# Last batch's epilogue: one output tile shared by column halves between VectorE and ScalarE plus GpSimd, with the order of the final normalisation steps rearranged

A Trainium2 kernel in raw Bass, reviewed for correctness before it was run.

## The reference

~~~python
import numpy as np
import jax
import jax.numpy as jnp
def _softmax(x, axis=-1):
    return jax.nn.softmax(x, axis=axis)
def _gelu(x):
    return jax.nn.gelu(x, approximate=True)
def _silu(x):
    return jax.nn.silu(x)
def _sigmoid(x):
    return jax.nn.sigmoid(x)
def _layernorm(x, axis=-1, eps=1e-05):
    m = jnp.mean(x, axis=axis, keepdims=True)
    v = jnp.var(x, axis=axis, keepdims=True)
    return (x - m) / jnp.sqrt(v + eps)
def _scatter_add(tgt, idx, src, axis=0):
    return tgt.at[idx].add(src)
def _segment_sum(src, seg, n):
    return jax.ops.segment_sum(src, seg, n)
kernel_name = 'mk_cond_seq_d1_seqx_r4_b5667f'
def setup_inputs(seed: int=0):
    np.random.seed(seed)
    _w = jnp.asarray
    def _rec_inputs():
        import jax
        import jax.numpy as jnp
        _rk = jax.random.key(seed)
        x = -1.528e-05 + 0.9999 * jax.random.normal(jax.random.fold_in(_rk, 1), (4, 512, 512), jnp.float32)
        _lenS = 512 - jax.random.randint(jax.random.fold_in(_rk, 7), (4,), 0, max(1, 512 // 4) + 1, jnp.int32)
        _lenS2 = 512 - jax.random.randint(jax.random.fold_in(_rk, 8), (4,), 0, max(1, 512 // 4) + 1, jnp.int32)
        itok_B_1_2 = jax.random.randint(jax.random.fold_in(_rk, 11), (4,), 1, 3, jnp.int32)
        return (x, itok_B_1_2)
    x, itok_B_1_2 = _rec_inputs()
    def _L0_cond_setup():
        import jax, jax.numpy as jnp
        import numpy as np
        B, S, H = (8, 512, 512)
        BN = 256
        E = 3
        LN_EPS = 1e-05
        key = jax.random.key(seed)
        ks = jax.random.split(key, 8)
        stream = jax.random.randint(ks[0], (B,), 0, E, dtype=jnp.int32)
        hidden_states = jax.random.normal(ks[1], (B, S, H), dtype=jnp.float32)
        W_down = jax.random.normal(ks[2], (E, H, BN), dtype=jnp.float32) * 0.02
        b_down = jnp.zeros((E, BN), dtype=jnp.float32)
        W_up = jax.random.normal(ks[3], (E, BN, H), dtype=jnp.float32) * 0.02
        b_up = jnp.zeros((E, H), dtype=jnp.float32)
        ln_w = jnp.ones((E, H), dtype=jnp.float32)
        ln_b = jnp.zeros((E, H), dtype=jnp.float32)
        return {'stream': stream, 'hidden_states': hidden_states, 'W_down': W_down, 'b_down': b_down, 'W_up': W_up, 'b_up': b_up, 'ln_w': ln_w, 'ln_b': ln_b}
    _L0_cond_all = _L0_cond_setup()
    _L0_cond_in = {k: v for k, v in _L0_cond_all.items() if k in ('W_down', 'b_down', 'W_up', 'b_up', 'ln_w', 'ln_b')}
    del _L0_cond_all
    return {'x': x, 'itok_B_1_2': itok_B_1_2, 'L0_cond_W_down': _L0_cond_in['W_down'], 'L0_cond_b_down': _L0_cond_in['b_down'], 'L0_cond_W_up': _L0_cond_in['W_up'], 'L0_cond_b_up': _L0_cond_in['b_up'], 'L0_cond_ln_w': _L0_cond_in['ln_w'], 'L0_cond_ln_b': _L0_cond_in['ln_b']}
def reference(x, itok_B_1_2, L0_cond_W_down, L0_cond_b_down, L0_cond_W_up, L0_cond_b_up, L0_cond_ln_w, L0_cond_ln_b):
    import jax
    import jax.numpy as jnp
    def _L0_cond_ref(stream, hidden_states, W_down, b_down, W_up, b_up, ln_w, ln_b):
        import jax, jax.numpy as jnp
        import numpy as np
        B, S, H = (8, 512, 512)
        BN = 256
        E = 3
        LN_EPS = 1e-05
        Wd = W_down[stream]
        bd = b_down[stream]
        Wu = W_up[stream]
        bu = b_up[stream]
        g = ln_w[stream]
        b = ln_b[stream]
        residual = hidden_states
        h = jnp.einsum('bsh,bhk->bsk', hidden_states, Wd) + bd[:, None, :]
        h = jax.nn.gelu(h, approximate=False)
        h = jnp.einsum('bsk,bkh->bsh', h, Wu) + bu[:, None, :]
        h = residual + h
        mean = jnp.mean(h, axis=-1, keepdims=True)
        var = jnp.mean(jnp.square(h - mean), axis=-1, keepdims=True)
        h = (h - mean) * jax.lax.rsqrt(var + LN_EPS)
        return h * g[:, None, :] + b[:, None, :]
    x = _L0_cond_ref(itok_B_1_2, x, L0_cond_W_down, L0_cond_b_down, L0_cond_W_up, L0_cond_b_up, L0_cond_ln_w, L0_cond_ln_b)
    return x
_drawn_inputs = setup_inputs
def setup_inputs(seed=0):
    import zlib
    import numpy as np
    out = dict(_drawn_inputs(seed))
    spreads = {'L0_cond_b_down': (0.0, 0.416),
     'L0_cond_b_up': (0.0, 0.1),
     'L0_cond_ln_w': (1.0, 0.2),
     'L0_cond_ln_b': (0.0, 0.1)}
    factors = {}
    for name, (base, spread) in spreads.items():
        noise = np.random.default_rng([zlib.crc32(name.encode()), seed]).standard_normal(out[name].shape)
        drawn = base * np.exp(spread * noise) if base else spread * noise
        out[name] = jnp.asarray(drawn.astype(out[name].dtype))
    for name, factor in factors.items():
        out[name] = (out[name] * factor).astype(out[name].dtype)
    return out
~~~

## The kernel before

This version passed the check below.

~~~python
from contextlib import ExitStack
import concourse.bass as bass
from concourse import mybir
F32 = mybir.dt.float32
F32R = mybir.dt.float32r
ACT = mybir.ActivationFunctionType
ALU = mybir.AluOpType
P = 128
WARM_UP_PRODUCTS = 12
EPS = 1e-5
DMA = 16
BIAS_PAD = 64
def conditional_adapter_kernel(
    nc: bass.Bass,
    x_cols: bass.AP,
    expert_of_batch: bass.AP,
    weights: bass.AP,
    ln_rows: bass.AP,
    out: bass.AP,
):
    B, _, _, HALF, S = x_cols.shape
    KT = 2 * HALF
    H = KT * P
    BN = (weights.shape[2] - BIAS_PAD) // (2 * KT * P) * P
    JT = BN // P
    TT = S // P
    BIAS0 = KT * BN
    WD_END = BIAS0 + 8
    WU0 = BIAS0 + BIAS_PAD
    WROW = WU0 + JT * H
    assert WROW == weights.shape[2] and JT + KT <= 8
    assert (B, KT, JT, TT) == (4, 4, 2, 4) and H <= 512 and S <= 512
    out_rows = out.rearrange("b (p t) h -> b p t h", t=TT)
    LAST = B - 1
    with ExitStack() as ctx:
        def sb(name, shape, dt=F32):
            return ctx.enter_context(nc.sbuf_tensor(name, shape, dt, align_bytes=64))
        def sem(name):
            return ctx.enter_context(nc.semaphore(name))
        x_raw = sb("x_raw", [P, B, KT, S])
        w_raw = sb("w_raw", [P, B, WROW])
        ln_gb = sb("ln_gb", [P, B, 2, H])
        x_res = sb("x_res", [P, 2, KT, S])
        x_hi = sb("x_hi", [P, 2, KT, S], F32R)
        x_lo = sb("x_lo", [P, 2, KT, S], F32R)
        wd_hi = sb("wd_hi", [P, 2, KT, BN], F32R)
        wd_lo = sb("wd_lo", [P, 2, KT, BN], F32R)
        wu_hi = sb("wu_hi", [P, 2, JT, H], F32R)
        wu_lo = sb("wu_lo", [P, 2, JT, H], F32R)
        hid_hi = sb("hid_hi", [P, 2, JT, S], F32R)
        hid_lo = sb("hid_lo", [P, 2, JT, S], F32R)
        result = sb("result", [P, 2, TT, H])
        stats = sb("stats", [P, 2, TT, 6])
        mean_var = sb("mean_var", [P, 2, TT, 2])
        var_eps = sb("var_eps", [P, 2, TT])
        rstd = sb("rstd", [P, 2, TT])
        minus_half = sb("minus_half", [P, TT])
        ident = sb("ident", [P, P])
        hid_ps = ctx.enter_context(nc.psum_tensor("hid_ps", [P, 2, JT, S], F32))
        y_ps = ctx.enter_context(nc.psum_tensor("y_ps", [P, TT, H], F32))
        def raw_wd(b, k0, k1):
            return w_raw[:, b, k0 * BN:k1 * BN].rearrange("q (k n) -> q k n", n=BN)
        def raw_wu(b, j0, j1):
            return w_raw[:, b, WU0 + j0 * H:WU0 + j1 * H].rearrange("q (j n) -> q j n", n=H)
        def bias_down(b, j):
            return w_raw[:, b, BIAS0 + j:BIAS0 + j + 1]
        def bias_up(b, k):
            return w_raw[:, b, BIAS0 + JT + k:BIAS0 + JT + k + 1]
        x_in = [[sem(f"x_in{b}{c}") for c in range(2)] for b in range(B)]
        first_wd_in = [sem(f"first_wd_in{c}") for c in range(2)]
        wd_in = [first_wd_in[1]] + [sem(f"wd_in{b}") for b in range(1, B)]
        wu_in = [sem(f"wu_in{b}") for b in range(B)]
        ln_in = [sem(f"ln_in{b}") for b in range(B)]
        stored = [[sem(f"stored{b}{c}") for c in range(2)] for b in range(LAST)]
        stored_last = [sem(f"stored_last{t}") for t in range(TT)]
        ident_zero = sem("ident_zero")
        ident_done = sem("ident_done")
        half_done = sem("half_done")
        first_wd_lo_done = sem("first_wd_lo_done")
        wd_lo_done = sem("wd_lo_done")
        wu_lo_done = sem("wu_lo_done")
        x_lo_done = sem("x_lo_done")
        rstd_done = sem("rstd_done")
        shifted = sem("shifted")
        first_wd_hi_done = sem("first_wd_hi_done")
        wd_hi_done = sem("wd_hi_done")
        wu_hi_done = sem("wu_hi_done")
        x_hi_done = sem("x_hi_done")
        x_res_done = sem("x_res_done")
        hid_hi_done = sem("hid_hi_done")
        hid_done = sem("hid_done")
        scaled = sem("scaled")
        early_x_hi_done = sem("early_x_hi_done")
        early_x_lo_done = sem("early_x_lo_done")
        hid_lo_done = sem("hid_lo_done")
        stats_done = sem("stats_done")
        mean_done = sem("mean_done")
        var_done = sem("var_done")
        centred = sem("centred")
        norm_done = sem("norm_done")
        last_norm_done = sem("last_norm_done")
        hid_ps_done = sem("hid_ps_done")
        res_placed = sem("res_placed")
        y_done = sem("y_done")
        EARLY = KT + HALF
        def psum_of_half(half):
            return LAST % 2 if half == 0 else 1 - LAST % 2
        def half_tokens(half):
            return slice(half * S // 2, (half + 1) * S // 2)
        SHARED_T = 1
        LAST_ON_DVE = [t for t in range(TT) if t != SHARED_T]
        block = ctx.enter_context(nc.Block())
        @block.sync
        def _(sp):
            expert = [sp.value_load(expert_of_batch[0:1, 0:1], min_val=0, max_val=weights.shape[0] - 1)]
            def row_of(b):
                return weights[bass.ds(expert[b], 1), :, :].rearrange("e q n -> (e q) n")
            def load_x(b, c):
                ks = slice(HALF * c, HALF * (c + 1))
                sp.dma_start(x_raw[:, b, ks, :], x_cols[b, c]).then_inc(x_in[b][c], DMA)
            def load_wd(b):
                sp.dma_start(w_raw[:, b, 0:WD_END], row_of(b)[:, 0:WD_END]).then_inc(wd_in[b], DMA)
            def load_wu(b):
                sp.dma_start(w_raw[:, b, WU0:WROW], row_of(b)[:, WU0:WROW]).then_inc(wu_in[b], DMA)
            def load_ln(b):
                sp.dma_start(ln_gb[:, b, :, :].rearrange("q a h -> q (a h)"),
                             ln_rows[bass.ds(expert[b], 1), :].to_broadcast([P, 2 * H])).then_inc(ln_in[b], DMA)
            def store(b):
                for c in range(2):
                    ts = slice(2 * c, 2 * c + 2)
                    sp.wait_ge(norm_done, TT * b + 2 * c + 2)
                    sp.dma_start(out_rows[b, :, ts, :], result[:, b % 2, ts, :]).then_inc(stored[b][c], DMA)
            sp.dma_start(w_raw[:, 0, 0:HALF * BN], row_of(0)[:, 0:HALF * BN]).then_inc(first_wd_in[0], DMA)
            sp.dma_start(w_raw[:, 0, HALF * BN:WD_END], row_of(0)[:, HALF * BN:WD_END]).then_inc(first_wd_in[1], DMA)
            load_wu(0)
            load_x(1, 0)
            load_x(1, 1)
            _, others = nc.values_load_multi_w_load_instructions(
                expert_of_batch[0:1, 1:B], engines=(mybir.EngineType.SP,), min_val=0, max_val=weights.shape[0] - 1)
            expert.extend(others)
            for b in range(1, B):
                if b > 1:
                    load_x(b, 0)
                    load_x(b, 1)
                load_wd(b)
                load_wu(b)
                load_ln(b - 1)
            load_ln(LAST)
            for b in range(LAST):
                store(b)
            for t in range(TT):
                if t == SHARED_T:
                    sp.wait_ge(shifted, 1)
                else:
                    sp.wait_ge(last_norm_done, LAST_ON_DVE.index(t) + 1)
                sp.dma_start(out_rows[LAST, :, t, :], result[:, LAST % 2, t, :]).then_inc(stored_last[t], DMA)
            for b in range(LAST):
                for c in range(2):
                    sp.wait_ge(stored[b][c], DMA)
            for t in range(TT):
                sp.wait_ge(stored_last[t], DMA)
        @block.gpsimd
        def _(pool):
            def lo_x(b, k):
                pool.wait_ge(x_hi_done, 2 * (b - 1) + k // HALF)
                nc.gpsimd.tensor_tensor(x_lo[:, b % 2, k, :], x_raw[:, b, k, :], x_hi[:, b % 2, k, :].bitcast(F32),
                                        ALU.subtract).then_inc(x_lo_done, 1)
            def lo_wd(b, c):
                pool.wait_ge(wd_hi_done, b)
                p, k0, k1 = b % 2, HALF * c, HALF * (c + 1)
                nc.gpsimd.tensor_tensor(wd_lo[:, p, k0:k1, :], raw_wd(b, k0, k1), wd_hi[:, p, k0:k1, :].bitcast(F32),
                                        ALU.subtract).then_inc(wd_lo_done, 1)
            def lo_wu(b, j):
                pool.wait_ge(wu_hi_done, b + 1)
                nc.gpsimd.tensor_tensor(wu_lo[:, b % 2, j, :], raw_wu(b, j, j + 1)[:, 0, :],
                                        wu_hi[:, b % 2, j, :].bitcast(F32), ALU.subtract).then_inc(wu_lo_done, 1)
            def inverse_std(b, t0, t1):
                pool.wait_ge(var_done, TT * b + t1)
                nc.gpsimd.tensor_tensor(rstd[:, b % 2, t0:t1], var_eps[:, b % 2, t0:t1], minus_half[:, t0:t1],
                                        ALU.pow).then_inc(rstd_done, t1 - t0)
            nc.gpsimd.memset(ident[:], 0.0).then_inc(ident_zero, 1)
            nc.gpsimd.memset(minus_half[:], -0.5).then_inc(half_done, 1)
            pool.wait_ge(ident_zero, 1)
            nc.gpsimd.affine_select(out=ident[:], in_=ident[:], compare_op=ALU.not_equal, fill=1.0, base=0,
                                    pattern=[[-1, P]], channel_multiplier=1).then_inc(ident_done, 1)
            pool.wait_ge(half_done, 1)
            pool.wait_ge(first_wd_hi_done, 1)
            nc.gpsimd.tensor_tensor(wd_lo[:, 0, :, P:BN], raw_wd(0, 0, KT)[:, :, P:BN],
                                    wd_hi[:, 0, :, P:BN].bitcast(F32), ALU.subtract).then_inc(first_wd_lo_done, 1)
            for b in range(B):
                for j in range(JT):
                    lo_wu(b, j)
                if b < LAST:
                    if b:
                        lo_x(b + 1, 0)
                        lo_x(b + 1, 1)
                    if b:
                        lo_wd(b + 1, 0)
                    lo_x(b + 1, 2)
                    lo_x(b + 1, 3)
                    if not b:
                        lo_wd(b + 1, 0)
                    lo_wd(b + 1, 1)
                    inverse_std(b, 0, 2)
                    inverse_std(b, 2, TT)
            for t in range(3):
                inverse_std(LAST, t, t + 1)
            pool.wait_ge(scaled, 1)
            nc.gpsimd.tensor_tensor(result[:, LAST % 2, SHARED_T, :], result[:, LAST % 2, SHARED_T, :],
                                    ln_gb[:, LAST, 1, :], ALU.add).then_inc(shifted, 1)
            inverse_std(LAST, 3, TT)
        @block.scalar
        def _(act):
            def hi_x(b, c):
                p, ks = b % 2, slice(HALF * c, HALF * (c + 1))
                act.wait_ge(x_in[b][c], DMA)
                if b >= 2 and c == 0:
                    act.wait_ge(hid_ps_done, JT * (b - 1))
                nc.scalar.activation(x_hi[:, p, ks, :], x_raw[:, b, ks, :], ACT.Copy).then_inc(x_hi_done, 1)
            def hi_wd(b):
                act.wait_ge(wd_in[b], DMA)
                nc.scalar.activation(wd_hi[:, b % 2, :, :], raw_wd(b, 0, KT), ACT.Copy).then_inc(wd_hi_done, 1)
            def hi_wu(b):
                act.wait_ge(wu_in[b], DMA)
                if b >= 2:
                    act.wait_ge(y_done, TT * (b - 1))
                nc.scalar.activation(wu_hi[:, b % 2, :, :], raw_wu(b, 0, JT), ACT.Copy).then_inc(wu_hi_done, 1)
            def residual(b):
                act.wait_ge(wd_in[b], DMA)
                if b >= 2:
                    act.wait_ge(res_placed, TT * (b - 1))
                for k in range(KT):
                    act.wait_ge(x_in[b][k // HALF], DMA)
                    nc.scalar.activation(x_res[:, b % 2, k, :], x_raw[:, b, k, :], ACT.Identity,
                                         bias=bias_up(b, k)).then_inc(x_res_done, 1)
            def gelu(b, j):
                p = b % 2
                act.wait_ge(hid_ps_done, JT * b + j + 1)
                nc.scalar.activation(hid_hi[:, p, j, :], hid_ps[:, p, j, :], ACT.Gelu,
                                     bias=bias_down(b, j)).then_inc(hid_hi_done, 1)
                nc.scalar.activation(hid_ps[:, p, j, :], hid_ps[:, p, j, :], ACT.Gelu,
                                     bias=bias_down(b, j)).then_inc(hid_done, 1)
            def gelu_half(half, j):
                p, q, tokens = LAST % 2, psum_of_half(half), half_tokens(half)
                act.wait_ge(hid_ps_done, JT * (LAST + half) + j + 1)
                nc.scalar.activation(hid_hi[:, p, j, tokens], hid_ps[:, q, j, 0:S // 2], ACT.Gelu,
                                     bias=bias_down(LAST, j)).then_inc(hid_hi_done, 1)
                nc.scalar.activation(hid_ps[:, q, j, 0:S // 2], hid_ps[:, q, j, 0:S // 2], ACT.Gelu,
                                     bias=bias_down(LAST, j)).then_inc(hid_done, 1)
            for c in range(2):
                act.dma_start(x_raw[:, 0, HALF * c:HALF * (c + 1), :], x_cols[0, c]).then_inc(x_in[0][c], DMA)
            nc.scalar.preload_act_table(ACT.Gelu)
            for c in range(2):
                act.wait_ge(first_wd_in[c], DMA)
            nc.scalar.activation(wd_hi[:, 0, :, P:BN], raw_wd(0, 0, KT)[:, :, P:BN],
                                 ACT.Copy).then_inc(first_wd_hi_done, 1)
            residual(0)
            hi_wu(0)
            gelu(0, 0)
            gelu(0, 1)
            hi_x(1, 1)
            hi_wd(1)
            for b in range(1, B):
                hi_wu(b)
                residual(b)
                if b < LAST:
                    hi_x(b + 1, 0)
                    hi_wd(b + 1)
                    gelu(b, 0)
                    gelu(b, 1)
                    hi_x(b + 1, 1)
            for half in range(2):
                for j in range(JT):
                    gelu_half(half, j)
            act.wait_ge(rstd_done, TT * LAST + SHARED_T + 1)
            act.wait_ge(centred, TT * LAST + SHARED_T + 1)
            nc.scalar.activation(result[:, LAST % 2, SHARED_T, :], y_ps[:, SHARED_T, :], ACT.Copy,
                                 scale=rstd[:, LAST % 2, SHARED_T:SHARED_T + 1]).then_inc(scaled, 1)
        @block.vector
        def _(dve):
            def split_x(b, k):
                p, n = b % 2, KT * b + k + 1
                dve.wait_ge(x_in[b][k // HALF], DMA)
                nc.vector.tensor_copy(x_hi[:, p, k, :], x_raw[:, b, k, :]).then_inc(early_x_hi_done, 1)
                dve.wait_ge(early_x_hi_done, n)
                nc.vector.tensor_tensor(x_lo[:, p, k, :], x_raw[:, b, k, :], x_hi[:, p, k, :].bitcast(F32),
                                        ALU.subtract).then_inc(early_x_lo_done, 1)
            def lo_hidden(b, j):
                p = b % 2
                dve.wait_ge(hid_done, JT * b + j + 1)
                nc.vector.tensor_tensor(hid_lo[:, p, j, :], hid_ps[:, p, j, :], hid_hi[:, p, j, :].bitcast(F32),
                                        ALU.subtract).then_inc(hid_lo_done, 1)
            def lo_hidden_half(half, j):
                p, q, tokens = LAST % 2, psum_of_half(half), half_tokens(half)
                dve.wait_ge(hid_done, JT * (LAST + half) + j + 1)
                nc.vector.tensor_tensor(hid_lo[:, p, j, tokens], hid_ps[:, q, j, 0:S // 2],
                                        hid_hi[:, p, j, tokens].bitcast(F32), ALU.subtract).then_inc(hid_lo_done, 1)
            def tile_stats(b, t):
                dve.wait_ge(y_done, TT * b + t + 1)
                nc.vector.bn_stats(stats[:, b % 2, t, :], y_ps[:, t, :]).then_inc(stats_done, 1)
            def moments(b, t):
                dve.wait_ge(stats_done, TT * b + t + 1)
                nc.vector.bn_aggr(mean_var[:, b % 2, t, :], stats[:, b % 2, t, :]).then_inc(mean_done, 1)
            def shift_var(b, t0, t1):
                dve.wait_ge(mean_done, TT * b + t1)
                nc.vector.tensor_scalar(var_eps[:, b % 2, t0:t1], mean_var[:, b % 2, t0:t1, 1], EPS, None,
                                        ALU.add).then_inc(var_done, t1 - t0)
            def centre(b, t):
                p = b % 2
                dve.wait_ge(mean_done, TT * b + t + 1)
                if t == 0:
                    dve.wait_ge(ln_in[b], DMA)
                nc.vector.scalar_tensor_tensor(out=y_ps[:, t, :], in0=y_ps[:, t, :], scalar=mean_var[:, p, t, 0:1],
                                               in1=ln_gb[:, b, 0, :], op0=ALU.subtract,
                                               op1=ALU.mult).then_inc(centred, 1)
            def finish(b, t):
                p, n = b % 2, TT * b + t + 1
                dve.wait_ge(rstd_done, n)
                dve.wait_ge(centred, n)
                if b >= 2:
                    dve.wait_ge(stored[b - 2][t // 2], DMA)
                nc.vector.scalar_tensor_tensor(out=result[:, p, t, :], in0=y_ps[:, t, :], scalar=rstd[:, p, t:t + 1],
                                               in1=ln_gb[:, b, 1, :], op0=ALU.mult, op1=ALU.add).then_inc(
                                                   last_norm_done if b == LAST else norm_done, 1)
            for k in range(KT):
                split_x(0, k)
            split_x(1, 0)
            for j in range(JT):
                lo_hidden(0, j)
            split_x(1, 1)
            for b in range(LAST):
                for t in range(0, TT, 2):
                    tile_stats(b, t)
                    tile_stats(b, t + 1)
                    moments(b, t)
                    moments(b, t + 1)
                    shift_var(b, t, t + 2)
                    centre(b, t)
                    centre(b, t + 1)
                if b + 1 < LAST:
                    finish(b, 0)
                    finish(b, 1)
                    lo_hidden(b + 1, 0)
                    finish(b, 2)
                    finish(b, 3)
                    lo_hidden(b + 1, 1)
                else:
                    finish(b, 0)
                    lo_hidden_half(0, 0)
                    finish(b, 1)
                    lo_hidden_half(0, 1)
                    finish(b, 2)
                    lo_hidden_half(1, 0)
                    finish(b, 3)
            for t in range(TT):
                tile_stats(LAST, t)
                moments(LAST, t)
                shift_var(LAST, t, t + 1)
                centre(LAST, t)
                if t in LAST_ON_DVE:
                    finish(LAST, t)
                if t == 0:
                    lo_hidden_half(1, 1)
        @block.tensor
        def _(pe):
            def warm_up():
                pe.wait_ge(ident_done, 1)
                for _ in range(WARM_UP_PRODUCTS):
                    nc.tensor.matmul(y_ps[:, 0, 0:P], ident[:], ident[:], start=True, stop=True)
            def down_whole(j):
                for k in range(KT):
                    if k % HALF == 0:
                        pe.wait_ge(x_in[0][k // HALF], DMA)
                        pe.wait_ge(first_wd_in[k // HALF], DMA)
                    last = nc.tensor.matmul(hid_ps[:, 0, j, :], raw_wd(0, k, k + 1)[:, 0, j * P:(j + 1) * P],
                                            x_raw[:, 0, k, :], start=(k == 0), stop=(k == KT - 1))
                last.then_inc(hid_ps_done, 1)
            def x_hi_ready(b, k):
                if KT * b + k < EARLY:
                    pe.wait_ge(early_x_hi_done, KT * b + k + 1)
                else:
                    pe.wait_ge(x_hi_done, 2 * (b - 1) + k // HALF)
            def x_lo_ready(b, k):
                if KT * b + k < EARLY:
                    pe.wait_ge(early_x_lo_done, KT * b + k + 1)
                else:
                    pe.wait_ge(x_lo_done, KT * (b - 1) + k + 1 - HALF)
            def wd_hi_ready(b):
                if b == 0:
                    pe.wait_ge(first_wd_hi_done, 1)
                else:
                    pe.wait_ge(wd_hi_done, b)
            def wd_lo_ready(b, k):
                if b == 0:
                    pe.wait_ge(first_wd_lo_done, 1)
                else:
                    pe.wait_ge(wd_lo_done, 2 * (b - 1) + k // HALF + 1)
            def down(b, j, first):
                p = b % 2
                cols = slice(j * P, (j + 1) * P)
                for k in range(KT):
                    if first:
                        wd_hi_ready(b)
                        x_hi_ready(b, k)
                    nc.tensor.matmul(hid_ps[:, p, j, :], wd_hi[:, p, k, cols], x_hi[:, p, k, :],
                                     start=(k == 0), stop=False)
                    if first:
                        x_lo_ready(b, k)
                    nc.tensor.matmul(hid_ps[:, p, j, :], wd_hi[:, p, k, cols], x_lo[:, p, k, :],
                                     start=False, stop=False)
                    if first:
                        wd_lo_ready(b, k)
                    last = nc.tensor.matmul(hid_ps[:, p, j, :], wd_lo[:, p, k, cols], x_hi[:, p, k, :],
                                            start=False, stop=(k == KT - 1))
                last.then_inc(hid_ps_done, 1)
            def down_half(half, j):
                b, p, q = LAST, LAST % 2, psum_of_half(half)
                cols = slice(j * P, (j + 1) * P)
                tokens = half_tokens(half)
                for k in range(KT):
                    if (half, j) == (0, 0):
                        wd_hi_ready(b)
                        x_hi_ready(b, k)
                    nc.tensor.matmul(hid_ps[:, q, j, 0:S // 2], wd_hi[:, p, k, cols], x_hi[:, p, k, tokens],
                                     start=(k == 0), stop=False)
                    if (half, j) == (0, 0):
                        x_lo_ready(b, k)
                    nc.tensor.matmul(hid_ps[:, q, j, 0:S // 2], wd_hi[:, p, k, cols], x_lo[:, p, k, tokens],
                                     start=False, stop=False)
                    if (half, j) == (0, 0):
                        wd_lo_ready(b, k)
                    last = nc.tensor.matmul(hid_ps[:, q, j, 0:S // 2], wd_lo[:, p, k, cols], x_hi[:, p, k, tokens],
                                            start=False, stop=(k == KT - 1))
                last.then_inc(hid_ps_done, 1)
            def place_residual(b, t):
                pe.wait_ge(x_res_done, KT * (b + 1))
                if b:
                    pe.wait_ge(norm_done, TT * (b - 1) + t + 1)
                for k in range(KT):
                    last = nc.tensor.matmul(y_ps[:, t, k * P:(k + 1) * P], x_res[:, b % 2, k, t * P:(t + 1) * P],
                                            ident[:], start=(k == 0), stop=False, is_transpose=True,
                                            skip_group_check=True)
                last.then_inc(res_placed, 1)
            def up(b, t, j):
                p = b % 2
                rows = slice(t * P, (t + 1) * P)
                n = JT * b + j + 1
                if b == LAST and t >= 2:
                    n += JT
                if t == 0 or (t == 2 and b == LAST):
                    pe.wait_ge(hid_hi_done, n)
                    pe.wait_ge(wu_hi_done, b + 1)
                    pe.wait_ge(wu_lo_done, JT * b + j + 1)
                nc.tensor.matmul(y_ps[:, t, :], hid_hi[:, p, j, rows], wu_hi[:, p, j, :],
                                 start=False, stop=False, skip_group_check=True)
                nc.tensor.matmul(y_ps[:, t, :], hid_hi[:, p, j, rows], wu_lo[:, p, j, :],
                                 start=False, stop=False, skip_group_check=True)
                if t == 0 or (t == 2 and b == LAST):
                    pe.wait_ge(hid_lo_done, n)
                last = nc.tensor.matmul(y_ps[:, t, :], hid_lo[:, p, j, rows], wu_hi[:, p, j, :],
                                        start=False, stop=(j == JT - 1), skip_group_check=True)
                if j == JT - 1:
                    last.then_inc(y_done, 1)
            warm_up()
            for b in range(LAST):
                if b == 0:
                    down_whole(0)
                else:
                    down(b, 0, True)
                down(b, 1, b == 0)
                for t in range(TT if b == 0 else 2):
                    place_residual(b, t)
                for t, j in [(0, 0), (1, 0), (0, 1), (1, 1)]:
                    up(b, t, j)
                for t in range(2, TT):
                    if b:
                        place_residual(b, t)
                    for j in range(JT):
                        up(b, t, j)
            down_half(0, 0)
            down_half(0, 1)
            down_half(1, 0)
            place_residual(LAST, 0)
            place_residual(LAST, 1)
            up(LAST, 0, 0)
            up(LAST, 0, 1)
            down_half(1, 1)
            up(LAST, 1, 0)
            up(LAST, 1, 1)
            for t in range(2, TT):
                place_residual(LAST, t)
                for j in range(JT):
                    up(LAST, t, j)
def kernel(x, itok_B_1_2, L0_cond_W_down, L0_cond_b_down, L0_cond_W_up, L0_cond_b_up, L0_cond_ln_w, L0_cond_ln_b):
    import numpy as np
    import concourse.bacc as bacc
    from concourse.bass_utils import run_bass_kernel_spmd
    x = np.asarray(x)
    B, S, H = x.shape
    E, _, BN = L0_cond_W_down.shape
    kt, jt, tt = H // P, BN // P, S // P
    by_partition = lambda a, n: np.asarray(a).reshape(E, n, P, -1).transpose(0, 2, 1, 3).reshape(E, P, -1)
    biases = np.concatenate([by_partition(L0_cond_b_down, jt), by_partition(L0_cond_b_up, kt)], axis=2)
    arrays = {
        "x_cols": np.ascontiguousarray(
            x.reshape(B, P, tt, 2, kt // 2, P).transpose(0, 3, 5, 4, 2, 1).reshape(B, 2, P, kt // 2, S)),
        "expert_of_batch": np.ascontiguousarray(np.asarray(itok_B_1_2).reshape(1, B)),
        "weights": np.concatenate([by_partition(L0_cond_W_down, kt),
                                   np.pad(biases, ((0, 0), (0, 0), (0, BIAS_PAD - jt - kt))),
                                   by_partition(L0_cond_W_up, jt)], axis=2),
        "ln_rows": np.concatenate([np.asarray(L0_cond_ln_w), np.asarray(L0_cond_ln_b)], axis=1),
    }
    nc = bacc.Bacc("TRN2", target_bir_lowering=False, num_devices=1)
    ins = [nc.dram_tensor(name, a.shape, mybir.dt.from_np(a.dtype), kind="ExternalInput").ap()
           for name, a in arrays.items()]
    out = nc.dram_tensor("out", (B, S, H), F32, kind="ExternalOutput").ap()
    conditional_adapter_kernel(nc, *ins, out)
    r = run_bass_kernel_spmd(nc, [arrays], core_ids=[0])
    return r.results[0]["out"]
~~~

## The change

The tail of the last batch is bound by VectorE, so a second tile of its final normalisation is partly moved off that engine. For token tile 2, VectorE scales and shifts columns 0 to 255. ScalarE scales columns 256 to 511 out of PSUM, and GpSimd then adds the layer-norm bias to them. GpSimd's inverse-deviation steps and VectorE's finish of tile 2 are reordered around the handoff, and the store of tile 2 waits for both halves.

~~~diff
--- before.py
+++ after.py
@@ -107,9 +107,12 @@
             return LAST % 2 if half == 0 else 1 - LAST % 2
         def half_tokens(half):
             return slice(half * S // 2, (half + 1) * S // 2)
         SHARED_T = 1
-        LAST_ON_DVE = [t for t in range(TT) if t != SHARED_T]
+        SPLIT_T = 2
+        DVE_COLS = slice(0, H // 2)
+        ACT_COLS = slice(H // 2, H)
+        LAST_ON_DVE = [0, 2, 3]
         block = ctx.enter_context(nc.Block())
         @block.sync
         def _(sp):
             expert = [sp.value_load(expert_of_batch[0:1, 0:1], min_val=0, max_val=weights.shape[0] - 1)]
@@ -152,8 +155,10 @@
                 if t == SHARED_T:
                     sp.wait_ge(shifted, 1)
                 else:
                     sp.wait_ge(last_norm_done, LAST_ON_DVE.index(t) + 1)
+                    if t == SPLIT_T:
+                        sp.wait_ge(shifted, 2)
                 sp.dma_start(out_rows[LAST, :, t, :], result[:, LAST % 2, t, :]).then_inc(stored_last[t], DMA)
             for b in range(LAST):
                 for c in range(2):
                     sp.wait_ge(stored[b][c], DMA)
@@ -202,14 +207,18 @@
                         lo_wd(b + 1, 0)
                     lo_wd(b + 1, 1)
                     inverse_std(b, 0, 2)
                     inverse_std(b, 2, TT)
-            for t in range(3):
-                inverse_std(LAST, t, t + 1)
+            inverse_std(LAST, 0, 1)
+            inverse_std(LAST, 1, 2)
             pool.wait_ge(scaled, 1)
             nc.gpsimd.tensor_tensor(result[:, LAST % 2, SHARED_T, :], result[:, LAST % 2, SHARED_T, :],
                                     ln_gb[:, LAST, 1, :], ALU.add).then_inc(shifted, 1)
+            inverse_std(LAST, 2, 3)
             inverse_std(LAST, 3, TT)
+            pool.wait_ge(scaled, 2)
+            nc.gpsimd.tensor_tensor(result[:, LAST % 2, SPLIT_T, ACT_COLS], result[:, LAST % 2, SPLIT_T, ACT_COLS],
+                                    ln_gb[:, LAST, 1, ACT_COLS], ALU.add).then_inc(shifted, 1)
         @block.scalar
         def _(act):
             def hi_x(b, c):
                 p, ks = b % 2, slice(HALF * c, HALF * (c + 1))
@@ -275,8 +284,13 @@
             act.wait_ge(rstd_done, TT * LAST + SHARED_T + 1)
             act.wait_ge(centred, TT * LAST + SHARED_T + 1)
             nc.scalar.activation(result[:, LAST % 2, SHARED_T, :], y_ps[:, SHARED_T, :], ACT.Copy,
                                  scale=rstd[:, LAST % 2, SHARED_T:SHARED_T + 1]).then_inc(scaled, 1)
+            act.wait_ge(rstd_done, TT * LAST + SPLIT_T + 1)
+            act.wait_ge(centred, TT * LAST + SPLIT_T + 1)
+            act.wait_ge(stored[LAST - 2][SPLIT_T // 2], DMA)
+            nc.scalar.activation(result[:, LAST % 2, SPLIT_T, ACT_COLS], y_ps[:, SPLIT_T, ACT_COLS], ACT.Copy,
+                                 scale=rstd[:, LAST % 2, SPLIT_T:SPLIT_T + 1]).then_inc(scaled, 1)
         @block.vector
         def _(dve):
             def split_x(b, k):
                 p, n = b % 2, KT * b + k + 1
@@ -312,16 +326,17 @@
                     dve.wait_ge(ln_in[b], DMA)
                 nc.vector.scalar_tensor_tensor(out=y_ps[:, t, :], in0=y_ps[:, t, :], scalar=mean_var[:, p, t, 0:1],
                                                in1=ln_gb[:, b, 0, :], op0=ALU.subtract,
                                                op1=ALU.mult).then_inc(centred, 1)
-            def finish(b, t):
+            def finish(b, t, cols=slice(0, H)):
                 p, n = b % 2, TT * b + t + 1
                 dve.wait_ge(rstd_done, n)
                 dve.wait_ge(centred, n)
                 if b >= 2:
                     dve.wait_ge(stored[b - 2][t // 2], DMA)
-                nc.vector.scalar_tensor_tensor(out=result[:, p, t, :], in0=y_ps[:, t, :], scalar=rstd[:, p, t:t + 1],
-                                               in1=ln_gb[:, b, 1, :], op0=ALU.mult, op1=ALU.add).then_inc(
+                nc.vector.scalar_tensor_tensor(out=result[:, p, t, cols], in0=y_ps[:, t, cols],
+                                               scalar=rstd[:, p, t:t + 1], in1=ln_gb[:, b, 1, cols],
+                                               op0=ALU.mult, op1=ALU.add).then_inc(
                                                    last_norm_done if b == LAST else norm_done, 1)
             for k in range(KT):
                 split_x(0, k)
             split_x(1, 0)
@@ -355,10 +370,13 @@
             for t in range(TT):
                 tile_stats(LAST, t)
                 moments(LAST, t)
                 shift_var(LAST, t, t + 1)
+                if t == TT - 1:
+                    dve.wait_ge(scaled, 2)
+                    finish(LAST, SPLIT_T, DVE_COLS)
                 centre(LAST, t)
-                if t in LAST_ON_DVE:
+                if t == 0 or t == TT - 1:
                     finish(LAST, t)
                 if t == 0:
                     lo_hidden_half(1, 1)
         @block.tensor
~~~

## The check

The check is the build for the chip, then a run in the instruction-level simulator with its race detector on. The run must end, and the outputs must be finite and agree with the reference within bounds. The ways it can end:

A. it passes
B. a data race: two accesses to the same memory (SBUF, PSUM or DRAM) that nothing orders, a PSUM bank conflict among them
C. a semaphore race: a wait that different increments can meet, or an increment or clear that is not ordered with a wait and can change what the wait sees
D. deadlock or hang: instructions wait on each other for ever, whether the build finds the cycle, the simulator stops, or the run times out
E. NaN or inf turns up in an output or on the way
F. wrong values: finite, but they differ from the reference by more than the check allows
G. a read of memory that was never written or still holds another tile's data, or an access out of bounds
H. the build refuses the kernel: no space, an operand or instruction that the hardware rules do not allow, or a check of the builder such as low-precision accumulation
I. the chip stops the program with an error

## The review, before the run

Constants: `B=4`, `LAST=3`, `TT=4`, `H=512`, `result` parity `LAST % 2 = 1`. Each `y_ps[:, t, :]` is 512 fp32, exactly one 2 KiB bank.

**Deadlock (highest risk, since VectorE now waits on ScalarE and ScalarE on GpSimd).**
- VectorE stops at `dve.wait_ge(scaled, 2)` in trip t=3. By then it has issued `centre(LAST, 2)` (`centred` = 15) and `shift_var(LAST, 3, 4)` (`var_done` = 16).
- ScalarE's second scaled copy needs `rstd_done` ≥ 15, `centred` ≥ 15 and `stored[1][1]` = 16.
- GpSimd reaches `rstd_done` = 14, then waits `scaled` ≥ 1. ScalarE supplies that from `rstd_done` ≥ 14 and `centred` ≥ 14, with nothing later needed.
- GpSimd then does its add and `inverse_std(LAST, 2, 3)` (`var_done` 15), which gives 15. `inverse_std(LAST, 3, TT)` needs `var_done` 16, issued before VectorE's wait. Only then does GpSimd wait for `scaled` 2.
- `finish(LAST, 3)` needs `rstd_done` 16, which precedes that GpSimd wait. No cycle.
- ScalarE reaches this tail only after all `gelu_half` calls. The last needs `hid_ps_done` 10 from `down_half(1, 1)`, which PE issues before `up(LAST, 1, 0)`. `lo_hidden_half(1, 1)` still follows `finish(LAST, 0)`, which needs `rstd_done` 13, `centred` 13 and `stored[1][0]`.
- No PE wait depends on `last_norm_done`. `place_residual(LAST, t)` uses `norm_done` up to 12, all from batches 0 to 2.

**PSUM bank of tile 2.**
- The bank is shared by two reading engines, and disjoint columns do not make that safe. The Trainium skill's "PSUM — Partial Sum Buffer" page says two engines on one bank and quadrant collide, reads against reads included.
- ScalarE reads after `centred` 15, that is, after VectorE's in-place write of that bank. Meanwhile VectorE touches only bank 3 (`tile_stats(LAST, 3)`) and SBUF statistics.
- VectorE returns to bank 2 only after `scaled` 2, which ScalarE posts on completion. PE's last write there precedes `y_done` 15.
- The `scaled` wait also puts `centre(LAST, 3)` after the ScalarE read.

**`result[:, 1, 2, :]`.**
- Its previous tenant is batch 1, stored as chunk c=1. ScalarE waits `stored[LAST - 2][SPLIT_T // 2]` = `stored[1][1]`, the right semaphore. VectorE's `finish` keeps its own wait.
- ScalarE and GpSimd own columns 256–511, ordered by `scaled` 2. VectorE owns 0–255. The byte ranges are disjoint and together cover all 512 columns, so nothing unwritten is stored.
- The store waits `last_norm_done` ≥ 2 and `shifted` ≥ 2, covering all writers.

**Semaphore counts.**
- `last_norm_done`: finishes run in order 0, 2, 3, giving 1, 2, 3. `LAST_ON_DVE = [0, 2, 3]` makes SP wait for 1, 2 and 3 for those tiles.
- `scaled` is raised only by ScalarE (1, then 2). `shifted` is raised only by GpSimd (1, then 2). SP's `shifted` 1 covers tile 1, and the first add precedes the second.
- `rstd_done` is still raised only by GpSimd and reaches 16. `centred`, `var_done` and `mean_done` keep their per-tile order.

**Other operands.**
- `rstd[:, 1, 2:3]` is read after `rstd_done` 15, and the later write touches column 3 only. The earlier kernel had the same adjacent-column pattern for tile 1.
- `ln_gb[:, LAST, 1, ACT_COLS]`: VectorE waited for `ln_in[3]` before `centre(LAST, 0)`. The chain `centred`, `scaled` carries that to GpSimd.
- Tile 1 on ScalarE has no `stored` wait of its own. `finish(LAST, 0)` still waits `stored[1][0]` before `centre(LAST, 1)`, so the old transitive ordering holds.

**Numerics and build.**
- The PSUM tile holds (y − mean)·g. Both halves compute that times rstd plus b in fp32.
- The Copy activation with a `[P, 1]` scale and the GpSimd add already run for tile 1. The new operands are plain 256-column slices.
- The default `cols=slice(0, H)` leaves other `finish` calls unchanged. No memory or semaphore is added.

Least trust: VectorE's wait on `scaled` 2 before `finish(LAST, SPLIT_T, DVE_COLS)`. It closes both the bank conflict and, by its position after `shift_var`, the possible cycle. Both trace clean.

A 93%, B 3%, C 1%, D 1%, E 0.3%, F 0.7%, G 0.4%, H 0.4%, I 0.2%

Forecast: A.

## The result

The version passed the check. It also gave the right result on a Trainium2 chip.

## An earlier try

An earlier version of this change failed with a data race:

~~~text
PsumBankConflict: PSUM bank conflict (core 0): DVE READ(y_ps) and the earlier Activation READ(y_ps) both use PSUM bank 6, partitions 0-31, and nothing orders them: the earlier instruction is Activation instruction #53 and engine DVE is only synchronized with Activation instructions through #52. Two engines may not access one 2048-byte PSUM bank within the same 32-partition quadrant at the same time, reads included and whether or not their bytes overlap (here partitions 0-127 on Activation and 0-127 on DVE): the bank is one single-ported RAM per partition and the hardware does not arbitrate. On trn2 the NEFF runs to completion and NRT reports TRAINIUM_NC_ERROR_TYPE_PSUM_COLLISION (NRT_EXEC_COMPLETED_WITH_ERR, code 1004), a colliding read can return corrupted data and a colliding Activation or DVE write is mostly dropped; measured for every pairing of a PE write, an Activation read or write and a DVE read or write in one block, clean across quadrants and across banks. Order the two with a semaphore wait, or put them on different banks. (neuron-cc's scheduler fences such pairs, in a pass concourse does not run; Tile serializes the accesses to each PSUM bank.)
[cut]
~~~

From that version to this one:

~~~diff
--- before.py
+++ after.py
@@ -334,7 +334,8 @@
                 if b >= 2:
                     dve.wait_ge(stored[b - 2][t // 2], DMA)
                 nc.vector.scalar_tensor_tensor(out=result[:, p, t, cols], in0=y_ps[:, t, cols],
-                                               scalar=rstd[:, p, t:t + 1], in1=ln_gb[:, b, 1, cols], op0=ALU.mult, op1=ALU.add).then_inc(
+                                               scalar=rstd[:, p, t:t + 1], in1=ln_gb[:, b, 1, cols],
+                                               op0=ALU.mult, op1=ALU.add).then_inc(
                                                    last_norm_done if b == LAST else norm_done, 1)
             for k in range(KT):
                 split_x(0, k)
@@ -371,6 +372,7 @@
                 moments(LAST, t)
                 shift_var(LAST, t, t + 1)
                 if t == TT - 1:
+                    dve.wait_ge(scaled, 2)
                     finish(LAST, SPLIT_T, DVE_COLS)
                 centre(LAST, t)
                 if t == 0 or t == TT - 1:
~~~

## Which parts matter

Each of these was run through the same check:

- the change without its part at lines 206 to 212 (from `for t in range(3):`) of the kernel before: deadlocked ("DeadlockException: Deadlock detected! / simulate(): machine quiescent with 5 timeline(s) still parked — deadlock: /   core 0 I-1037: parked on SemWait { wait: SyncWait { sync_type: semaphore, id: 97, ant_name: Some("barrier_Pool_Activation_PE_DVE_SP_release"), wait_mode: sem_ge_imm, wait_value: Some(1), wait_reg: None }, receive_overhead_ns: 4 }")
- the change without its part at lines 279 to 279 (from `@block.vector`) of the kernel before: deadlocked ("DeadlockException: Deadlock detected! / simulate(): machine quiescent with 6 timeline(s) still parked — deadlock: /   core 0 I-1030: parked on DeviceAcquire { device: Engine { engine: Pool, component: WAIT_STAGE }, role: OTHER, parts: DeviceParts { mask: 65535, mode: 0 } }")
- the change without its part at lines 322 to 360 (from `nc.vector.scalar_tensor_tensor(out=result[:, p, t, :], in0=y_ps[:, t, `) of the kernel before: failed with a data race ("PsumBankConflict: PSUM bank conflict (core 0): DVE READ(y_ps) and the earlier Activation READ(y_ps) both use PSUM bank 6, partitions 0-31, and nothing orders them: the earlier instruction is Activation instruction #53 and engine DVE is only synchronized with Activation instructions through #52. Two engines may not access one 2048-byte PSUM bank within the same 32-partition quadrant at the same time, reads included and whether or not their bytes overlap (here partitions 0-127 on Activation and 0-127 on DVE): the bank is one single-ported RAM per partition")

## Why

**PSUM bank of tile 2, the deciding place.** `hid_ps` is `[P, 2, JT, S]` in fp32, four 2 KiB banks. `y_ps` fills the other four, one bank per tile. The reported bank 6 is therefore tile 2 if `hid_ps` lies first, and ScalarE reads only tiles 1 and 2 of `y_ps`.

Both engines read that tile: ScalarE takes `y_ps[:, SPLIT_T, ACT_COLS]`, and VectorE takes columns 0 to 255 through `finish(LAST, SPLIT_T, DVE_COLS)`. Both wait for `centred` 15 and `rstd_done` 15, so those waits order each read after the centring write but not against the other read. The columns are disjoint, yet the bank is the same.

`dve.wait_ge(scaled, 2)` supplies the missing order, because ScalarE raises `scaled` to 2 only with its second scaled copy. The earlier try decides this. Apart from a line break, it differs only in lacking that wait, and it failed with "DVE READ(y_ps) and the earlier Activation READ(y_ps) both use PSUM bank 6". Leaving out the whole VectorE part gave the same conflict.

**No cycle.**
- In the code VectorE runs `centre(LAST, 2)` and `shift_var(LAST, 2, 3)` in trip t=2, before its wait in trip t=3.
- GpSimd runs `inverse_std(LAST, 2, 3)` after its wait for `scaled` 1 and before its wait for `scaled` 2.
- ScalarE's second copy therefore gets `centred` 15 and `rstd_done` 15 from work that stands ahead of both waits on `scaled` 2.

A slip that would break this is moving `pool.wait_ge(scaled, 2)` ahead of `inverse_std(LAST, 2, 3)`. GpSimd would then wait for ScalarE while ScalarE waits for `rstd_done` 15 from GpSimd (not run).

**Every raised threshold has its increment.**
- Without the ScalarE part, ScalarE's program ends after `scaled` reaches 1. VectorE in trip t=3 and GpSimd at its last step both wait for 2, and the run deadlocked.
- Without the GpSimd part, `shifted` stops at 1. SP's `sp.wait_ge(shifted, 2)` before the store of tile 2 can never pass, and that run deadlocked too.

The two messages name a barrier of the five engines and a GpSimd wait stage, not these semaphores. The link to `scaled` and `shifted` comes from counting the code.

**Reuse of `result[:, 1, 2, :]`.** Batch 1's second store, counted by `stored[1][1]`, reads this place. VectorE first waits for that semaphore inside `finish(LAST, SPLIT_T, DVE_COLS)`, which now comes after ScalarE's write. ScalarE therefore needs its own `act.wait_ge(stored[LAST - 2][SPLIT_T // 2], DMA)`. Without it nothing in the code orders its write after that store (not run).

**Store of tile 2.** `last_norm_done` goes 1, 2, 3 for tiles 0, 2, 3, matching `LAST_ON_DVE = [0, 2, 3]`. The added `shifted` 2 covers GpSimd's half. Without that wait the store could read columns 256 to 511 during the add (not run).

**Not settled.** No run removes only the `stored` wait, or only SP's second wait. No timing is shown, so whether the tail became shorter is unknown.

## On a chip

The version gave the right result on a Trainium2 chip, but one good run could not by itself rule out a bank overlap that depends on timing. The Trainium skill's "PSUM — Partial Sum Buffer" page says the hardware does not arbitrate such a collision, and that an increment attached to an engine instruction fires on its completion. That the two reads cannot overlap rests on that page and on `dve.wait_ge(scaled, 2)` in the code, and nothing shown gives the kernel's speed.

## The review in hindsight

The forecast of a pass was right. The deciding step was treating the bank, not the columns, as the shared thing: "The bank is shared by two reading engines, and disjoint columns do not make that safe." It then found the ordering in "VectorE returns to bank 2 only after `scaled` 2". The earlier try failed at exactly that spot.

The semaphore counts for `last_norm_done`, `scaled` and `shifted` were also right. Naming the `scaled` 2 wait as least trusted pointed at the line that separates the failing try from this version.

One reason given there is wrong. The review says the wait closes the possible cycle "by its position after `shift_var`". Had the wait stood before `shift_var(LAST, 3, 4)`, ScalarE would still get `centred` 15 and `rstd_done` 15 from VectorE's trip t=2 and from GpSimd's `inverse_std(LAST, 2, 3)`, so `scaled` would still reach 2 (not run). What prevents the cycle is that `centre(LAST, 2)`, `shift_var(LAST, 2, 3)` and `inverse_std(LAST, 2, 3)` stand ahead of the waits on `scaled` 2.

## What to carry to other kernels

When one PSUM tile is split by columns between two engines, look for a semaphore from one engine's access to the other's, because disjoint columns and two reads still conflict within a bank and quadrant. A wait that both engines share on an earlier producer does not order them against each other. When a handoff raises a wait's threshold, find the instruction that makes the extra increment, and check that everything it needs stands ahead of the waits on it.
